# Reordering the step lists around the end of the first attention layer and the first feed-forward block

A Trainium2 kernel in raw Bass, reviewed for correctness before it was run.

## The reference

~~~python
import numpy as np
import jax
import jax.numpy as jnp
def _softmax(x, axis=-1):
    return jax.nn.softmax(x, axis=axis)
def _gelu(x):
    return jax.nn.gelu(x, approximate=True)
def _silu(x):
    return jax.nn.silu(x)
def _sigmoid(x):
    return jax.nn.sigmoid(x)
def _layernorm(x, axis=-1, eps=1e-05):
    m = jnp.mean(x, axis=axis, keepdims=True)
    v = jnp.var(x, axis=axis, keepdims=True)
    return (x - m) / jnp.sqrt(v + eps)
def _scatter_add(tgt, idx, src, axis=0):
    return tgt.at[idx].add(src)
def _segment_sum(src, seg, n):
    return jax.ops.segment_sum(src, seg, n)
kernel_name = 'mk_sandwich_d2_jaxref_r8_2c8213'
def setup_inputs(seed: int=0):
    np.random.seed(seed)
    _w = jnp.asarray
    def _L0_attn_setup():
        import jax, jax.numpy as jnp
        import numpy as np
        DIM = 256
        HEAD_DIM = 128
        NUM_HEADS = 16
        BATCH = 2
        SEQ = 256
        key = jax.random.key(seed)
        k1, k2, k3 = jax.random.split(key, 3)
        qkv_out = (NUM_HEADS + 2 * NUM_HEADS) * HEAD_DIM
        x = jax.random.normal(k1, (BATCH, SEQ, DIM), dtype=jnp.float32)
        w_qkv = jax.random.normal(k2, (qkv_out, DIM), dtype=jnp.float32) * (1.0 / np.sqrt(DIM))
        w_out = jax.random.normal(k3, (DIM, NUM_HEADS * HEAD_DIM), dtype=jnp.float32) * (1.0 / np.sqrt(NUM_HEADS * HEAD_DIM))
        return {'x': x, 'w_qkv': w_qkv, 'w_out': w_out}
    _L0_attn_in = _L0_attn_setup()
    def _L0_ffn_setup():
        import jax, jax.numpy as jnp
        import numpy as np
        D_MODEL = 256
        D_EXPERT = 1024
        EPS = 1e-08
        def ternary_quant(w):
            scale = jnp.mean(jnp.abs(w)) + EPS
            q = jnp.clip(jnp.round(w / scale), -1.0, 1.0) * scale
            return w + jax.lax.stop_gradient(q - w)
        key = jax.random.key(seed)
        k_x, k_up, k_gate, k_down = jax.random.split(key, 4)
        std_in = 1.0 / np.sqrt(D_MODEL)
        std_exp = 1.0 / np.sqrt(D_EXPERT)
        return {'x': jax.random.normal(k_x, (4, 256, D_MODEL), dtype=jnp.float32), 'W_up': jax.random.normal(k_up, (D_EXPERT, D_MODEL), dtype=jnp.float32) * std_in, 'W_gate': jax.random.normal(k_gate, (D_EXPERT, D_MODEL), dtype=jnp.float32) * std_in, 'W_down': jax.random.normal(k_down, (D_MODEL, D_EXPERT), dtype=jnp.float32) * std_exp}
    _L0_ffn_in = _L0_ffn_setup()
    def _L1_attn_setup():
        import jax, jax.numpy as jnp
        import numpy as np
        N_HEAD = 16
        W_SCALE = 0.02
        def _mla_forward(x, Wdq, Wuq, Wdkv, Wuk, Wuv, Wo):
            B, T, C = x.shape
            nh = N_HEAD
            hs = C // nh
            Lkv = Wdkv.shape[0]
            k_eff = (Wdq.T @ Wuq.T @ Wuk).reshape(nh, hs, Lkv)
            v_eff = (Wuv.T @ Wo.T).reshape(Lkv, nh, hs).transpose(1, 0, 2)
            c_kv = x @ Wdkv.T
            q = (x @ Wdq.T @ Wuq.T).reshape(B, T, nh, hs).transpose(0, 2, 1, 3)
            q_lat = jnp.einsum('bhtd,hdl->bhtl', q, k_eff)
            scores = jnp.einsum('bhtl,bsl->bhts', q_lat, c_kv) / jnp.sqrt(jnp.float32(hs))
            causal = jnp.tril(jnp.ones((T, T), dtype=bool))
            scores = jnp.where(causal[None, None, :, :], scores, jnp.finfo(scores.dtype).min)
            attn = jax.nn.softmax(scores, axis=-1)
            ctx = jnp.einsum('bhts,bsl->bhtl', attn, c_kv)
            y = jnp.einsum('bhtl,hld->bhtd', ctx, v_eff)
            y = y.transpose(0, 2, 1, 3).reshape(B, T, C)
            return (y, c_kv)
        def _reference_tuple_inner(x, Wdq, Wuq, Wdkv, Wuk, Wuv, Wo):
            y, updated_kv_cache = _mla_forward(x, Wdq, Wuq, Wdkv, Wuk, Wuv, Wo)
            return (y, updated_kv_cache)
        key = jax.random.key(seed)
        ks = jax.random.split(key, 7)
        B, T, C, Lq, Lkv = (2, 256, 256, 64, 64)
        x = jax.random.normal(ks[0], (B, T, C), dtype=jnp.float32)
        Wdq = jax.random.normal(ks[1], (Lq, C), dtype=jnp.float32) * W_SCALE
        Wuq = jax.random.normal(ks[2], (C, Lq), dtype=jnp.float32) * W_SCALE
        Wdkv = jax.random.normal(ks[3], (Lkv, C), dtype=jnp.float32) * W_SCALE
        Wuk = jax.random.normal(ks[4], (C, Lkv), dtype=jnp.float32) * W_SCALE
        Wuv = jax.random.normal(ks[5], (C, Lkv), dtype=jnp.float32) * W_SCALE
        Wo = jax.random.normal(ks[6], (C, C), dtype=jnp.float32) * W_SCALE
        return {'x': x, 'Wdq': Wdq, 'Wuq': Wuq, 'Wdkv': Wdkv, 'Wuk': Wuk, 'Wuv': Wuv, 'Wo': Wo}
    _L1_attn_in = _L1_attn_setup()
    def _L1_ffn_setup():
        import jax, jax.numpy as jnp
        import numpy as np
        HIDDEN = 256
        INTER = 688
        LUT_SIZE = 16
        def _ghost_linear(x, idx, lut):
            w = lut[idx]
            return jnp.einsum('bsh,oh->bso', x, w)
        key = jax.random.key(seed)
        k_x, k_lut, k_g, k_u, k_d = jax.random.split(key, 5)
        x = jax.random.normal(k_x, (2, 512, HIDDEN), dtype=jnp.float32)
        lut = jax.random.normal(k_lut, (LUT_SIZE,), dtype=jnp.float32) * 0.02
        gate_idx = jax.random.randint(k_g, (INTER, HIDDEN), 0, LUT_SIZE, dtype=jnp.int32)
        up_idx = jax.random.randint(k_u, (INTER, HIDDEN), 0, LUT_SIZE, dtype=jnp.int32)
        down_idx = jax.random.randint(k_d, (HIDDEN, INTER), 0, LUT_SIZE, dtype=jnp.int32)
        return {'x': x, 'lut': lut, 'gate_idx': gate_idx, 'up_idx': up_idx, 'down_idx': down_idx}
    _L1_ffn_in = _L1_ffn_setup()
    _d = {'L0_attn_x': _L0_attn_in['x'], 'L0_attn_w_qkv': _L0_attn_in['w_qkv'], 'L0_attn_w_out': _L0_attn_in['w_out'], 'L0_ffn_W_up': _L0_ffn_in['W_up'], 'L0_ffn_W_gate': _L0_ffn_in['W_gate'], 'L0_ffn_W_down': _L0_ffn_in['W_down'], 'L1_attn_Wdq': _L1_attn_in['Wdq'], 'L1_attn_Wuq': _L1_attn_in['Wuq'], 'L1_attn_Wdkv': _L1_attn_in['Wdkv'], 'L1_attn_Wuk': _L1_attn_in['Wuk'], 'L1_attn_Wuv': _L1_attn_in['Wuv'], 'L1_attn_Wo': _L1_attn_in['Wo'], 'L1_ffn_lut': _L1_ffn_in['lut'], 'L1_ffn_gate_idx': _L1_ffn_in['gate_idx'], 'L1_ffn_up_idx': _L1_ffn_in['up_idx'], 'L1_ffn_down_idx': _L1_ffn_in['down_idx']}
    _x0 = _d['L0_attn_x']
    _d['L0_attn_x'] = jax.random.normal(jax.random.fold_in(jax.random.key(seed), 1), (1, 1024, 256), dtype=_x0.dtype)
    del _x0
    return _d
def reference(L0_attn_x, L0_attn_w_qkv, L0_attn_w_out, L0_ffn_W_up, L0_ffn_W_gate, L0_ffn_W_down, L1_attn_Wdq, L1_attn_Wuq, L1_attn_Wdkv, L1_attn_Wuk, L1_attn_Wuv, L1_attn_Wo, L1_ffn_lut, L1_ffn_gate_idx, L1_ffn_up_idx, L1_ffn_down_idx):
    def _L0_attn_ref(x, w_qkv, w_out):
        import jax, jax.numpy as jnp
        import numpy as np
        DIM = 256
        HEAD_DIM = 128
        NUM_HEADS = 16
        BATCH = 2
        SEQ = 256
        B, S, _ = x.shape
        H, D = (NUM_HEADS, HEAD_DIM)
        qkv = (x @ w_qkv.T).reshape(B, S, 3 * H, D)
        q = qkv[:, :, :H]
        k = qkv[:, :, H:2 * H]
        v = qkv[:, :, 2 * H:]
        scale = 1.0 / jnp.sqrt(jnp.asarray(D, dtype=x.dtype))
        logits = jnp.einsum('bqhd,bkhd->bhqk', q, k) * scale
        weights = jax.nn.softmax(logits.astype(jnp.float32), axis=-1).astype(logits.dtype)
        combined = jnp.einsum('bhqk,bkhd->bqhd', weights, v).reshape(B, S, H * D)
        return combined @ w_out.T
    def _L0_ffn_ref(x, W_up, W_gate, W_down):
        import jax, jax.numpy as jnp
        import numpy as np
        D_MODEL = 256
        D_EXPERT = 1024
        EPS = 1e-08
        def ternary_quant(w):
            scale = jnp.mean(jnp.abs(w)) + EPS
            q = jnp.clip(jnp.round(w / scale), -1.0, 1.0) * scale
            return w + jax.lax.stop_gradient(q - w)
        wu = ternary_quant(W_up)
        wg = ternary_quant(W_gate)
        wd = ternary_quant(W_down)
        up = jnp.einsum('bsd,ed->bse', x, wu)
        gate = jnp.einsum('bsd,ed->bse', x, wg)
        hidden = jax.nn.silu(up) * gate
        return jnp.einsum('bse,de->bsd', hidden, wd)
    def _L1_attn_ref(x, Wdq, Wuq, Wdkv, Wuk, Wuv, Wo):
        import jax, jax.numpy as jnp
        import numpy as np
        N_HEAD = 16
        W_SCALE = 0.02
        def _mla_forward(x, Wdq, Wuq, Wdkv, Wuk, Wuv, Wo):
            B, T, C = x.shape
            nh = N_HEAD
            hs = C // nh
            Lkv = Wdkv.shape[0]
            k_eff = (Wdq.T @ Wuq.T @ Wuk).reshape(nh, hs, Lkv)
            v_eff = (Wuv.T @ Wo.T).reshape(Lkv, nh, hs).transpose(1, 0, 2)
            c_kv = x @ Wdkv.T
            q = (x @ Wdq.T @ Wuq.T).reshape(B, T, nh, hs).transpose(0, 2, 1, 3)
            q_lat = jnp.einsum('bhtd,hdl->bhtl', q, k_eff)
            scores = jnp.einsum('bhtl,bsl->bhts', q_lat, c_kv) / jnp.sqrt(jnp.float32(hs))
            causal = jnp.tril(jnp.ones((T, T), dtype=bool))
            scores = jnp.where(causal[None, None, :, :], scores, jnp.finfo(scores.dtype).min)
            attn = jax.nn.softmax(scores, axis=-1)
            ctx = jnp.einsum('bhts,bsl->bhtl', attn, c_kv)
            y = jnp.einsum('bhtl,hld->bhtd', ctx, v_eff)
            y = y.transpose(0, 2, 1, 3).reshape(B, T, C)
            return (y, c_kv)
        def _reference_tuple_inner(x, Wdq, Wuq, Wdkv, Wuk, Wuv, Wo):
            y, updated_kv_cache = _mla_forward(x, Wdq, Wuq, Wdkv, Wuk, Wuv, Wo)
            return (y, updated_kv_cache)
        return _reference_tuple_inner(x, Wdq, Wuq, Wdkv, Wuk, Wuv, Wo)[0]
    def _L1_ffn_ref(x, lut, gate_idx, up_idx, down_idx):
        import jax, jax.numpy as jnp
        import numpy as np
        HIDDEN = 256
        INTER = 688
        LUT_SIZE = 16
        def _ghost_linear(x, idx, lut):
            w = lut[idx]
            return jnp.einsum('bsh,oh->bso', x, w)
        gate = _ghost_linear(x, gate_idx, lut)
        up = _ghost_linear(x, up_idx, lut)
        h = jax.nn.silu(gate) * up
        return _ghost_linear(h, down_idx, lut)
    x = L0_attn_x
    x = x + _layernorm(_L0_attn_ref(_layernorm(x, axis=-1), L0_attn_w_qkv, L0_attn_w_out), axis=-1)
    x = x + _layernorm(_L0_ffn_ref(_layernorm(x, axis=-1), L0_ffn_W_up, L0_ffn_W_gate, L0_ffn_W_down), axis=-1)
    x = x + _layernorm(_L1_attn_ref(_layernorm(x, axis=-1), L1_attn_Wdq, L1_attn_Wuq, L1_attn_Wdkv, L1_attn_Wuk, L1_attn_Wuv, L1_attn_Wo), axis=-1)
    x = x + _layernorm(_L1_ffn_ref(_layernorm(x, axis=-1), L1_ffn_lut, L1_ffn_gate_idx, L1_ffn_up_idx, L1_ffn_down_idx), axis=-1)
    return x
_drawn_inputs = setup_inputs
def setup_inputs(seed=0):
    import zlib
    import numpy as np
    out = dict(_drawn_inputs(seed))
    spreads = {}
    factors = {'L1_attn_Wdq': 8.0, 'L1_attn_Wuq': 8.0, 'L1_attn_Wuk': 8.0}
    for name, (base, spread) in spreads.items():
        noise = np.random.default_rng([zlib.crc32(name.encode()), seed]).standard_normal(out[name].shape)
        drawn = base * np.exp(spread * noise) if base else spread * noise
        out[name] = jnp.asarray(drawn.astype(out[name].dtype))
    for name, factor in factors.items():
        out[name] = (out[name] * factor).astype(out[name].dtype)
    return out
~~~

## The kernel before

This version passed the check below.

Parts that the change does not touch are left out, as marked.

~~~python
from contextlib import ExitStack
import concourse.bass as bass
from concourse import mybir
F32 = mybir.dt.float32
F32R = mybir.dt.float32r
I32 = mybir.dt.int32
BF16 = mybir.dt.bfloat16
F16 = mybir.dt.float16
ALU = mybir.AluOpType
ACT = mybir.ActivationFunctionType
AX = mybir.AxisListType
P = 128
NT = 8
D = 256
H0 = 16
NU = 2 * H0
NE = 1024
NI = 688
NIP = 768
LN_EPS = 1e-5
Q_EPS = 1e-8
SCALE0 = 128.0 ** -0.5
NEG = -(2.0 ** 100)
E_UP = 2.0 ** 15
X_UP = 2.0 ** 11
NE_RING = 3
NWO = 3
NSB = 3
WB = 6
NA = 7
class Signal:
    def __init__(self, sem, ended, by, step=1):
        self.sem, self.ended, self.by, self.step, self.n, self.at = sem, ended, by, step, 0, {}
    def mark(self, *key):
        self.n += self.step
        self.at[key] = self.n
        if self.step == 1:
            self.ended[self.by] = (self.sem, self.n)
        return self.sem, self.n
    def __getitem__(self, key):
        return self.sem, self.at[key if isinstance(key, tuple) else (key,)]
    def __contains__(self, key):
        return (key if isinstance(key, tuple) else (key,)) in self.at
class Waits:
    def __init__(self, engine):
        self.engine, self.passed = engine, {}
    def wait_ge(self, sem, value):
        if self.passed.get(sem.name, 0) < value:
            self.passed[sem.name] = value
            self.engine.wait_ge(sem, value)
    def each(self, tokens):
        for token in tokens:
            if token is not None:
                self.wait_ge(*token)
def f32(ap):
    return ap.bitcast(F32)
def unit(u):
    return 2 * (u // 4) + u % 2, u % 4 // 2
def unit_of(h, half):
    return 4 * (h // 2) + 2 * half + h % 2
def cuts(w):
    if w <= 512:
        return [(0, max(w, 256))]
    return [(0, 384), (384, 256)] if w == 640 else [(0, 512), (512, w - 512)]
def merge(a, b):
    sa, sb = sum(c for c, f in a), sum(c for c, f in b)
    todo, done_a, done_b = [], 0.0, 0.0
    a, b = list(a), list(b)
    while a or b:
        if a and (not b or done_a * sb <= done_b * sa):
            done_a += a[0][0]
            todo.append(a.pop(0))
        else:
            done_b += b[0][0]
            todo.append(b.pop(0))
    return todo
def steps_of(todo):
    return [f for c, f in todo]
SEQ3 = [(k, 0) for k in range(4)] + [(k, 1) for k in range(8)]
def order_of_heads():
    tables = 7
    width = [("lut", t, v) for t in range(3) for v in range(16)]
    prep = []
    for m in range(3):
        others = [("tern_load", m)] + [("abs_sum", m, c) for c in range(4)] + [("threshold", m)]
        others += [("ternary", m, c) for c in range(4)]
        for step, n in zip(others, (4, 1, 1, 1, 2, 2, 1, 1, 1, 2)):
            prep += [step] + width[:n]
            del width[:n]
    prep += width
    prep += [("lut", t, v) for t in range(3, tables) for v in range(16)]
    def project(what, *at):
        return [(what, *at), (what + "_hi", *at), (what + "_lo", *at)]
    before = ("t0 t1 n0 n1 n2 n3 k0 K0 n4 n5 n6 T0 Q0 v0 n7 T1 X0 x0 y0 Q1 X1 y1 X2 y2 x1 x2 x3 e0 v1 h0 S0 M0 "
             "v2 y3 e1 X3 x4 S1 i0 v3 M1 X4 S2 v4 e2 l0 M2 i1 i2 y4 x5 M3 S3 X5 y5 h2 l2 l1 h1 X6 X7 e3 y6 y7 "
             "x7 x6").split()
    firsts = [("qk", 0, 1, 0), ("qk", 0, 0, 0), ("qk", 0, 1, 1), ("qk", 1, 1, 0), ("qk", 1, 0, 0), ("qk", 1, 1, 1),
              ("v", 0, 0), ("v", 0, 1)]
    todo = []
    for step in before:
        what, j = step[0], int(step[1])
        if what == "t":
            todo.append(("stats", 0, 1, 4 * j, 4))
        elif what == "n":
            todo.append(("norm_in", 0, j))
        elif what == "T":
            todo.append(("turn_in", 0, j))
        elif what == "k":
            todo.append(("square_wqk", j))
        elif what == "K":
            todo.append(("norm_wqk", j))
        elif what == "Q":
            todo.append(("split_wqk", j))
            todo.append(("load_wqk", j + 2))
        elif what == "v":
            todo.append((("square_wv", "norm_wv", "scale_wv", "turn_norm", "split_wv")[j], 0))
        elif what in "Xxy":
            todo.append(project(*firsts[j])["Xxy".index(what)])
        else:
            todo.append(({"S": "scores", "M": "max", "e": "exp", "i": "row_inv", "h": "cast_e", "l": "rest_e"}[what], 0, j))
    todo += [("load_wv", 2), ("split_wo", 0), ("load_wo", 1), ("square_wv", 2)]
    loads = []
    order = ("i3 f0 F0 h3 A7 M0 l3 S0 p0 e0 X0 x0 i0 h0 M1 e1 S1 x1 O0 y0 l0 S2 X1 o0 i1 p1 w1 y1 w0 h1 S3 M2 "
             "p4 A0 A1 X2 A2 A3 l1 p2 e2 x2 i2 A4 M3 A5 A6 h2 y2 l2 w2 p3 e3").split()
    last = ("f0 o0 w3 i3 A7 O0 L0 h3 l3 L1 F0 L2 L3 A0 L4 A1 A2 A3 w5 A4 L5 L6 L7 A5 A6 w4").split()
    end = ("F0 o0 A7 U0 f0 O0 O1 U1 o1").split()
    slots = ["p0", "p1", "p2", "p3", "p4"]
    out0 = [("norm_out", 1, t) for t in range(4)]
    in0 = [("norm_in", 1, t) for t in range(4)]
    beside = {"L0": [("stats", 1, 0, 0, 4)], "L1": out0[0:2], "L2": out0[2:4], "L3": [("stats", 1, 1, 0, 4)],
              "L4": in0[0:2], "L5": in0[2:4], "L6": [("silu_table", 0)], "L7": [("turn_in", 1, 0)],
              "w3": [("tern_wide", 0)], "w4": [("tern_wide", 1)], "w5": [("tern_wide", 2)],
              "U0": [("up_gate", 0, 0, 0)], "U1": [("up_gate", 0, 1, 0)]}
    weights = {(0, "w0"): [("norm_wv", 2)], (0, "w1"): [("scale_wv", 2), ("square_wqk", 2)],
               (0, "w2"): [("turn_norm", 2), ("split_wv", 2), ("norm_wqk", 2)],
               (1, "w0"): [("split_wqk", 2)], (1, "w2"): [("split_wo", 1)], (2, "w0"): [("split_wqk", 3)],
               (3, "w1"): [("split_wo", 2)], (3, "w2"): [("square_wv", 4)]}
    after = {"split_wqk": ("load_wqk", 2), "split_wv": ("load_wv", 2), "split_wo": ("load_wo", 1)}
    for u in range(NU + 1):
        g, r = u // 4, u % 4
        h2 = 2 * g
        proj = ([("qk", h2, 0, 1), ("v", h2, 2), ("v", h2, 3)],
                [("qk", h2 + 1, 0, 1), ("v", h2 + 2, 0), ("v", h2 + 2, 1)],
                [("qk", h2 + 2, 1, 0), ("qk", h2 + 2, 0, 0), ("qk", h2 + 2, 1, 1)],
                [("qk", h2 + 3, 1, 0), ("qk", h2 + 3, 0, 0), ("qk", h2 + 3, 1, 1)])[r]
        proj = [at for at in proj if at[1] < H0 and u < NU]
        for step in (order if u < NU - 1 else last if u < NU else end):
            what, j = step[0], int(step[1])
            if what in "SMe":
                todo.append(({"S": "scores", "M": "max", "e": "exp"}[what], u + 1, j))
            elif what in "ihl":
                todo.append(({"i": "row_inv", "h": "cast_e", "l": "rest_e"}[what], u if j == 3 else u + 1, j))
            elif what == "A" and j < NA:
                todo.append(("attend", u, j))
            elif what == "A" and u > 0:
                todo.append(("attend", u - 1, j))
            elif what in "fF" and u > 0:
                todo.append(({"f": "finish_hi", "F": "finish_lo"}[what], u - 1))
            elif what in "Oo" and r < 2 and g > 0:
                todo.append(({"O": "out_proj", "o": "out_add"}[what], g - 1, 1, j if u == NU else r))
            elif what in "Oo" and r >= 2:
                todo.append(({"O": "out_proj", "o": "out_add"}[what], g, 0, r - 2))
            elif what in "Xxy" and j < len(proj):
                todo.append(project(*proj[j])["Xxy".index(what)])
            if step == "l1":
                todo += loads
                loads = []
            for kind, ahead in weights.get((r, step), []):
                if h2 + ahead < H0:
                    todo.append((kind, h2 + ahead))
                    if kind in after and h2 + ahead + after[kind][1] < H0:
                        loads.append((after[kind][0], h2 + ahead + after[kind][1]))
            if step in slots and u > 0 and prep:
                left = len(slots) * (NU - 1 - u) - slots.index(step)
                n = -(-len(prep) // max(1, left))
                todo += prep[:n]
                del prep[:n]
            todo += beside.get(step, [])
    return todo + [("reuse", "heads")]
def hidden_steps(f, steps):
    todo, unsplit, early = [], [], {(0, 0, 0), (0, 1, 0), (1, 0, 0), (1, 1, 0)}
    second = False
    for step in steps:
        if step[0] == "hidden":
            e, half = step[1:]
            if (f, e, half) not in early:
                todo.append(("up_gate", f, e, half))
            todo.append(("hidden", f, e, half))
            unsplit.append((e, half))
            if half == 0 or second:
                while len(unsplit) > 1:
                    todo.append(("split_hidden", f, *unsplit.pop(0)))
        elif step[0] == "split":
            while unsplit:
                todo.append(("split_hidden", f, *unsplit.pop(0)))
        else:
            todo.append(step)
            second = second or step == ("down", f, 1)
    return todo
def order_of_ffn0():
    b1, b2 = 1, 2
    todo = [("stats", b1, 0, 4, 4), ("values_zero",), ("maxima_zero",), ("hidden", 0, 0), ("hidden", 1, 0)]
    todo += [("norm_out", b1, t) for t in range(4, 8)]
    todo += [("hidden", 2, 0), ("stats", b1, 1, 4, 4), ("hidden", 3, 0), ("split_q",), ("hidden", 4, 0)]
    todo += [("norm_in", b1, t) for t in range(4, 8)]
    todo += [("fold_b",), ("split_dw",), ("hidden", 5, 0), ("hidden", 6, 0), ("fold_k", 0), ("hidden", 7, 0),
             ("fold_k", 1), ("keys_zero", 3), ("split",), ("fold_v",), ("turn_in", b1, 1),
             ("down", 0, 0), ("down", 0, 1), ("hidden", 0, 1), ("stats", b2, 0, 0, 4), ("hidden", 1, 1)]
    todo += [("norm_out", b2, t) for t in range(4)]
    todo += [("hidden", 2, 1), ("stats", b2, 1, 0, 4), ("hidden", 3, 1), ("hidden", 4, 1), ("hidden", 5, 1)]
    todo += [("norm_in", b2, t) for t in range(4)]
    todo += [("hidden", 6, 1), ("turn_in", b2, 0), ("hidden", 7, 1), ("keys_zero", 0), ("keys_zero", 1),
             ("split",), ("point", "ffn0"), ("reuse", "ffn0")]
    return hidden_steps(0, todo)
def norms(what, b, t0, n):
    return [(what, b, t) for t in range(t0, t0 + n)]
def order_of_latent():
    def proj(p):
        return [(0.75 * (1 + which), ("project", p, which, half)) for half in range(2) for which in range(2)]
    def maxima(p):
        return [(0.1 + 0.001 * cuts(P * (i8 + 1))[part][1], ("row_max", 2 * p + hh, i8, part))
                for i8 in range(8) for part in range(1 + i8 // 4) for hh in range(2)]
    def shifts(p):
        return [(0.6, ("shift", p, half)) for half in range(2)]
    def ahead(g):
        if g == 3:
            return ([(0.5, ("split_gu", m)) for m in range(4)] + [(0.2, ("split_dn", e)) for e in range(6)])
        p = 2 * g + 2
        second = maxima(p + 1)
        second[1:1] = shifts(p)
        return maxima(p)[:12] + merge(maxima(p)[12:], proj(p + 1)) + second
    def cost3(i):
        k, half = SEQ3[i]
        return 0.2 + 0.1 * (4 * half + 4 - max(k, 4 * half))
    def behind(g):
        todo = []
        for k in range(10):
            if k < 8:
                todo += [(0.2 + 0.1 * (8 - k), ("weights", 4 * g + j, k)) for j in (0, 1)]
            if k == 1 and g > 0:
                todo.append((0.1, ("heads_out", g - 1, 1)))
            if k == 6:
                todo.append((0.1, ("heads_out", g, 0)))
            if k == 1:
                todo[4 - (g > 0):4 - (g > 0)] = shifts(2 * g + 1)
            if k == 7 and g < 2:
                todo += proj(2 * g + 4)
            if 1 <= k <= 8:
                todo += [(0.2 + 0.1 * (9 - k), ("weights", 4 * g + j, k - 1)) for j in (2, 3)]
            if k >= 2:
                todo.append((0.03, ("combine", g, k - 2)))
        return todo
    beside3 = {(6, 2): [("heads_out", 3, 0)], (7, 0): [("stats", 3, 0, 0, 4)],
               (8, 0): norms("norm_out", 3, 0, 4), (9, 0): [("stats", 3, 1, 0, 4)],
               (10, 0): norms("norm_in", 3, 0, 4), (11, 0): [("turn_in", 3, 0)]}
    def beside(i, place):
        return [(0.1 if n == 0 else 0.0, s) for n, s in enumerate(beside3.get((i, place), []))]
    def last_group():
        todo = []
        for i in range(14):
            if i < 12:
                todo += [(cost3(i), ("weights3", 12 + j, *SEQ3[i])) for j in (0, 1)]
            if i == 1:
                todo.append((0.1, ("heads_out", 2, 1)))
                todo[3:3] = shifts(7)
            todo += beside(i, 0)
            if 1 <= i <= 12:
                todo += [(cost3(i - 1), ("weights3", 12 + j, *SEQ3[i - 1])) for j in (2, 3)]
            todo += beside(i, 1)
            if i >= 2:
                todo.append((0.1, ("combine3", *SEQ3[i - 2])))
            todo += beside(i, 2)
        return todo
    low = steps_of([f for p in (0, 1) for f in maxima(p)[:8]])
    todo = [("down", 0, 2), ("down", 0, 3), ("stats", 2, 0, 4, 2), ("latent", 1, 0)]
    todo += norms("norm_out", 2, 4, 2)
    todo += [("point", "latent"), ("keys_zero", 2), ("stats", 2, 0, 6, 2), ("latent", 0, 0), ("stats", 2, 1, 4, 2)]
    todo += norms("norm_out", 2, 6, 2)
    todo += [("project", 0, 1, 0), ("project", 0, 0, 0)]
    todo += norms("norm_in", 2, 4, 2)
    todo += [("stats", 2, 1, 6, 2), ("project", 1, 1, 0), ("project", 1, 0, 0)]
    todo += low[0:8]
    todo += norms("norm_in", 2, 6, 2)
    todo += [("turn_in", 2, 1), ("reuse", "latent")]
    todo += low[8:16]
    todo += [("latent", 1, 1), ("latent", 0, 1)]
    todo += [("project", p, which, 1) for p in (0, 1) for which in (1, 0)]
    todo += [("after_down",)]
    todo += steps_of(merge([(1.0, ("values", t)) for t in range(8)], maxima(0)[8:] + shifts(0)))
    first = behind(0)
    todo += steps_of(merge(first[:4], merge(maxima(1)[8:], proj(2))))
    todo += steps_of(merge(first[4:], ahead(0)))
    for g in range(1, 4):
        todo += steps_of(merge(behind(g) if g < 3 else last_group(), ahead(g)))
    todo += [("silu_table", 1), ("up_gate", 1, 0, 0), ("heads_out", 3, 1), ("up_gate", 1, 1, 0), ("point", "ffn1"),
             ("stats", 3, 0, 4, 2), ("stats", 3, 0, 6, 2), ("reuse", "ffn1")]
    return todo
def order_of_ffn1():
    todo = [("hidden", 0, 0)] + norms("norm_out", 3, 4, 4) + [("hidden", 1, 0), ("stats", 3, 1, 4, 2),
            ("stats", 3, 1, 6, 2), ("hidden", 2, 0), ("hidden", 3, 0)] + norms("norm_in", 3, 4, 4)
    todo += [("hidden", 4, 0), ("turn_in", 3, 1), ("hidden", 5, 0), ("split",), ("hidden", 0, 1), ("hidden", 1, 1),
             ("down", 1, 0), ("down", 1, 1), ("hidden", 2, 1), ("stats", 4, 0, 0, 4), ("hidden", 3, 1),
             ("hidden", 4, 1)] + norms("norm_out", 4, 0, 4)
    todo += [("hidden", 5, 1), ("split",), ("down", 1, 2), ("stats", 4, 0, 4, 2)] + norms("norm_out", 4, 4, 2)
    todo += [("down", 1, 3), ("stats", 4, 0, 6, 1), ("norm_out", 4, 6), ("stats", 4, 0, 7, 1), ("norm_out", 4, 7)]
    return hidden_steps(1, todo)
def build(nc, a, out):
    with ExitStack() as top:
        ended = {}
        def signal(name, by, step=1):
            return Signal(top.enter_context(nc.semaphore(name)), ended, by, step)
        def landing(name):
            return signal(name, "DMA", 16)
        def sbuf(ctx, name, shape, dt=F32):
            return ctx.enter_context(nc.sbuf_tensor(name, shape, dt))
        ps = top.enter_context(nc.psum_tensor("ps", [P, 8, 512], F32))
        X = sbuf(top, "X", [P, NT, D])
        XN = sbuf(top, "XN", [P, NT, D])
        with ExitStack() as ctx:
            xh, xl = (sbuf(ctx, n, [P, 2, 1024], F16) for n in ("xh", "xl"))
        XH = sbuf(top, "XH", [P, 2, 1024], F32R)
        XL = sbuf(top, "XL", [P, 2, 1024], F32R)
        ident = sbuf(top, "ident", [P, P])
        QH, QL, KH, KL = (sbuf(top, n, [P, 2, 1024], F32R) for n in ("QH", "QL", "KH", "KL"))
        st = sbuf(top, "st", [P, 2, NT, 6])
        mv = sbuf(top, "mv", [P, 2, NT, 2])
        rs = sbuf(top, "rs", [P, 2, NT])
        ve = sbuf(top, "ve", [P, 2, NT])
        nm = sbuf(top, "nm", [P, 2, NT])
        nb = sbuf(top, "nb", [P, 2, NT])
        mhalf = sbuf(top, "mhalf", [P, NT])
        tern = sbuf(top, "tern", [P, 3, 2048], BF16)
        tsc = sbuf(top, "tsc", [P, 16])
# ... lines 334 to 337 left out
        with ExitStack() as ctx:
            VH, VL = (sbuf(ctx, n, [P, 2, NT, 256], F16) for n in ("VH", "VL"))
# ... lines 340 to 352 left out
            EP = sbuf(ctx, "EP", [P, NE_RING, 2, 1024], F16)
            ET16 = sbuf(ctx, "ET16", [P, 2, 16, 512], F16)
            OH, OL = (sbuf(ctx, n, [P, 4, 512], F32R) for n in ("OH", "OL"))
# ... lines 356 to 361 left out
        QW = [sbuf(top, f"QW{i}", [P, 1024], F32R) for i in range(2)]
        KW = [sbuf(top, f"KW{i}", [P, 1024], F32R) for i in range(2)]
        VW = [sbuf(top, f"VW{i}", [P, 512], F32R) for i in range(2)]
        DW = [[sbuf(top, f"DW{m}{i}", [P, 2, P], F32R) for i in range(2)] for m in range(2)]
        pat = sbuf(top, "pat", [P, 16])
        CS = [sbuf(top, f"CS{m}", [P, 1024], F32R) for m in range(2)]
        VX = sbuf(top, "VX", [P, NT, 512])
        NM = sbuf(top, "NM", [P, 2, NT, P])
# ... lines 370 to 372 left out
        with ExitStack() as ctx:
# ... lines 374 to 378 left out
            B2 = sbuf(ctx, "B2", [64, P])
            ffn0_tiles = ffn_tiles(ctx, "f0", 8)
        with ExitStack() as ctx:
            Q2B = sbuf(ctx, "Q2", [P, 2, 1024], F32R)
# ... lines 383 to 385 left out
            ET = sbuf(ctx, "ET", [P, 10, 1024])
# ... lines 387 to 390 left out
        YS = tern[:, 1, :].bitcast(F32)
        R2 = tern[:, 2, :].bitcast(F32).rearrange("p (a n) -> p a n", a=2)
        TU = [t[:, :, :].rearrange("p a n -> p (a n)") for t in (QH, QL, KH)]
        raw = wgu[:, :, :].rearrange("p a n -> p (a n)")
        vx4 = VX[:, :, :].rearrange("p t (h c) -> p t h c", h=16)
        KT = [QH, QL, KH, KL]
        Q2 = [XL[:, 0, :], XL[:, 1, :], Q2B[:, 0, :], Q2B[:, 1, :]]
        OB = ps[:, 7, :]
        YB = ps[:, 6:8, :].rearrange("p a n -> p (a n)")
        SI, HF, HH, HL = zip(ffn0_tiles, ffn1_tiles)
        SCALES = [(tsc[:, 0:1], tsc[:, 1:2], tsc[:, 2:3]), (1.0, 1.0, 1.0)]
        NTILE = [8, 6]
        GU = [QW[0], QW[1], KW[0], KW[1]]
        GL = [KT[m // 2][:, m % 2, :] for m in range(4)]
        DN = [CS[e // 4][:, e % 4 * D:e % 4 * D + D] for e in range(6)]
        DL = [VW[e // 2][:, e % 2 * D:e % 2 * D + D] for e in range(4)]
# ... lines 407 to 416 left out
        TABLES = [(wdn[:, 2 * c:2 * c + 2, :].rearrange("p a n -> p (a n)"),
# ... lines 418 to 484 left out
        BANK = {}
        POINT = {}
        POOL_DONE = {}
        free_work, free_scores, free_ring = [None] * 2, [None] * NSB, [None] * 6
        last_taken, attending = [0, 0], False
        OB_FREE = {}
# ... lines 491 to 557 left out
        SUMS = {}
        for step in HEADS:
# ... lines 560 to 624 left out
            elif what == "finish_lo":
                o_lo.mark(*at)
            elif what == "out_proj":
                o_projected.mark(*at)
            elif what == "out_add":
                o_added.mark(*at)
            elif what == "tern_load":
# ... lines 632 to 656 left out
        for step in HEADS:
# ... lines 658 to 679 left out
            elif what == "turn_norm":
                take_work(step, v_unit[at])
            elif what == "out_proj":
                take_work(step, o_added[at])
            elif what == "threshold":
# ... lines 685 to 690 left out
        TERN_WIDE = [tern_wide(m) for m in (2, 0, 1)]
# ... lines 692 to 699 left out
        def mark_ffn(what, *at):
# ... lines 701 to 713 left out
            elif what == "split_hidden":
                h_hi.mark(*at)
                hf_free[at[0], BANK[("up_gate", *at)][0]] = h_lo.mark(*at)
            elif what == "down":
                downed.mark(*at, 0)
                downed.mark(*at, 1)
# ... lines 720 to 726 left out
        for step in FFN0:
# ... lines 728 to 731 left out
            if what == "turn_in":
                turn_in_banks(take_single, *at)
            elif what == "fold_b":
                folded.mark("b")
                take_single(step, fold_hi.mark("b"))
            elif what in ("fold_k", "fold_v"):
                folded.mark(*step)
                fold_hi.mark(*step)
                take_single(step, fold_lo.mark(*step))
            elif what == "split_q":
                dq_hi.mark("q")
                dq_lo.mark("q")
            elif what == "split_dw":
                for m in range(2):
                    dq_hi.mark(m)
                    dq_lo.mark(m)
            elif what in ("values_zero", "maxima_zero"):
                zeroed.mark(what)
                if what == "maxima_zero":
                    zeroed.mark("ones")
            elif what == "keys_zero":
                POINT[step] = ended["PE"]
                zeroed.mark("keys", *at, 0)
# ... lines 755 to 768 left out
        for step in LATENT:
            what, at = step[0], step[1:]
            POOL_DONE[step] = ended["POOL"]
            if mark_norms(*step):
                continue
            if what == "down":
                downed.mark(*at, 0)
                downed.mark(*at, 1)
                take_single(step, f_out.mark(*at))
            elif what == "turn_in":
                turn_in_banks(take_ring, *at)
            elif what == "keys_zero":
                POINT[step] = ended["PE"]
                zeroed.mark("keys", *at, 0)
# ... lines 783 to 817 left out
            elif what == "weights":
# ... lines 819 to 822 left out
                for c, n in cuts(1024 - P * k):
                    weighed.mark(h, k, c)
                    take_ring((*step, c), weight_exped.mark(h, k, c))
                    weighed.at[h, k, "last"] = weighed.n
                    weight_exped.at[h, k, "last"] = weight_exped.n
                    if c == 0:
                        masked.mark(h, k)
# ... lines 830 to 894 left out
        def downed_tile(t):
            i = BANK["down", 1, t // 2][0]
            return ps[:, 0 if t == 7 else 6 + i, t % 2 * D:t % 2 * D + D]
        def up_products(f, e, cs):
# ... lines 899 to 961 left out
        def _(e):
            w = Waits(e)
            def three(dst, lh, ll, rh, rl, first, last):
                e.matmul(dst, lh, rh, start=first, stop=False)
                e.matmul(dst, lh, rl, start=False, stop=False)
                return e.matmul(dst, ll, rh, start=False, stop=last)
            def turn_in(b, half, bank_of):
                for k in range(2):
# ... lines 970 to 977 left out
            def up_gate(b, f, n, half):
# ... lines 979 to 982 left out
                for o, pairs in up_products(f, n, slice(half * 512, half * 512 + 512)):
# ... lines 984 to 986 left out
                    mm.then_inc(uped.sem, 1)
            def down(f, j):
                i, freed = BANK["down", f, j]
                bank = ps[:, 6 + i, :]
                w.each([freed])
# ... lines 992 to 1002 left out
            for step in HEADS:
# ... lines 1004 to 1068 left out
                elif what == "attend":
# ... lines 1070 to 1079 left out
                    mm.then_inc(attended.sem, 1)
                elif what == "out_proj":
                    g, half, c = at
                    i, freed = BANK[step]
# ... lines 1084 to 1104 left out
            for step in FFN0:
# ... lines 1106 to 1108 left out
                elif what == "up_gate":
                    up_gate(1, *at)
                elif what == "down":
                    down(*at)
                elif what == "fold_b":
                    i, freed = BANK[step]
                    w.each([freed, *L1_IN])
                    for k in range(2):
                        mm = e.matmul(ps[0:64, 6 + i, 0:P], wu[:, k, :], wk[:, k, :], start=k == 0, stop=k == 1)
                    mm.then_inc(folded.sem, 1)
                elif what == "fold_k":
                    c, = at
                    i, freed = BANK[step]
                    w.each([freed])
                    w.wait_ge(*fold_hi["b"])
                    e.matmul(ps[:, 6 + i, :], B2[:, :], wq_r[:, c * 512:c * 512 + 512],
                             start=True, stop=True).then_inc(folded.sem, 1)
                elif what == "fold_v":
                    i, freed = BANK[step]
                    w.each([freed])
# ... lines 1129 to 1131 left out
            for step in LATENT:
                what, at = step[0], step[1:]
                if what == "down":
                    down(*at)
                elif what == "turn_in":
                    turn_in(*at, 0)
# ... lines 1138 to 1152 left out
                elif what == "values":
# ... lines 1154 to 1156 left out
                    w.wait_ge(*c_split[1, t // 4])
                    w.wait_ge(*fold_lo["fold_v"])
                    for q in range(2):
                        mm = e.matmul(ps[:, i, :], CS[1][:, t * P:t * P + P], VW[q][:, :], start=q == 0, stop=q == 1)
                    mm.then_inc(valued.sem, 1)
                elif what == "project":
# ... lines 1163 to 1169 left out
                    else:
                        w.wait_ge(*fold_lo["fold_k", p // 4])
                    for q in range(2):
                        mm = e.matmul(ps[:, i, :], (QW, KW)[which][q][:, p * P:p * P + P], CS[which][:, cs],
# ... lines 1174 to 1207 left out
                elif what == "combine":
                    g, k = at
                    w.wait_ge(*v_set[k])
                    for half in range(2):
# ... lines 1212 to 1215 left out
                        for j in range(4):
                            h = 4 * g + j
                            w.wait_ge(*masked[h, k])
                            w.wait_ge(*weight_exped[h, k, "last"])
                            e.matmul(YB[32 * j:32 * j + 32, q0:q1], VX[:, k, 32 * h:32 * h + 32],
                                     ET[:, ET_OF[h, k][0], q0 - P * k:q1 - P * k], start=k == 0,
# ... lines 1222 to 1256 left out
            for step in FFN1:
# ... lines 1258 to 1260 left out
                elif what == "up_gate":
                    up_gate(3, *at)
                elif what == "down":
                    down(*at)
        @block.scalar
        def _(e):
# ... lines 1267 to 1290 left out
            def split_hidden(f, n, half):
# ... lines 1292 to 1295 left out
                e.copy(HH[f][:, n, :], HF[f][:, r, :]).then_inc(h_hi.sem, 1)
            def down(f, j):
                i = BANK["down", f, j][0]
                w.wait_ge(*downed[f, j, 1])
                e.mul(XN[:, 2 * j:2 * j + 2, :], ps[:, 6 + i, :].rearrange("p (i n) -> p i n", i=2),
# ... lines 1301 to 1393 left out
            for step in FFN0:
# ... lines 1395 to 1403 left out
                elif what == "split_hidden":
                    split_hidden(*at)
                elif what == "down":
                    down(*at)
                elif what == "fold_b":
                    w.wait_ge(*folded["b"])
                    e.copy(B2[:, :], ps[0:64, 6 + BANK[step][0], 0:P]).then_inc(fold_hi.sem, 1)
                elif what == "fold_k":
                    c, = at
                    w.wait_ge(*folded[step])
                    e.mul(KW[0][:, c * 512:c * 512 + 512], ps[:, 6 + BANK[step][0], :], 0.25).then_inc(fold_hi.sem, 1)
                elif what == "fold_v":
                    w.wait_ge(*folded[step])
                    e.copy(VW[0][:, :], ps[:, 6 + BANK[step][0], :]).then_inc(fold_hi.sem, 1)
                elif what == "reuse":
                    w.each(POINT["ffn0"].values())
            for step in LATENT:
# ... lines 1421 to 1425 left out
                elif what == "turn_in":
                    turn_in(*at, 0)
                elif what == "down":
                    down(*at)
                elif what == "reuse":
                    w.each(POINT[at[0]].values())
# ... lines 1432 to 1500 left out
        def _(e):
# ... lines 1502 to 1553 left out
            for step in HEADS:
# ... lines 1555 to 1598 left out
                elif what == "rest_e":
# ... lines 1600 to 1602 left out
                    e.scalar_tensor_tensor(out=EP[:, n % NE_RING, 1, :], in0=SB(u, j),
                                           scalar=rinv[:, c:c + 1], in1=EP[:, n % NE_RING, 0, :], op0=ALU.mult,
                                           op1=ALU.subtract).then_inc(e_lo.sem, 1)
                elif what == "out_add":
                    g, half, c = at
                    t = 4 * half + 2 * c
                    src = ps[:, WB + BANK["out_proj", g, half, c][0], :].rearrange("p (i n) -> p i n", i=2)
                    w.wait_ge(*o_projected[at])
                    if g == 0:
# ... lines 1612 to 1703 left out
                elif what == "tern_wide" and at[0] > 0:
                    w.wait_ge(*scored[NU - 1, 3])
                    e.tensor_copy(TU[at[0]], tern[:, at[0], :]).then_inc(tern_wide_v.sem, 1)
                elif what == "reuse":
                    w.each(POINT["heads"].values())
            for step in FFN0:
# ... lines 1710 to 1718 left out
                elif what == "split_hidden":
                    split_hidden(*at)
                elif what == "fold_k":
                    cs = slice(at[0] * 512, at[0] * 512 + 512)
                    w.wait_ge(*fold_hi[step])
                    e.scalar_tensor_tensor(out=KW[1][:, cs], in0=ps[:, 6 + BANK[step][0], :], scalar=0.25,
                                           in1=f32(KW[0][:, cs]), op0=ALU.mult,
                                           op1=ALU.subtract).then_inc(fold_lo.sem, 1)
                elif what == "fold_v":
                    w.wait_ge(*fold_hi[step])
                    e.tensor_tensor(VW[1][:, :], ps[:, 6 + BANK[step][0], :], f32(VW[0][:, :]),
# ... lines 1730 to 1732 left out
            for step in LATENT:
# ... lines 1734 to 1769 left out
                elif what == "row_max":
                    h, i8, part = at
                    p, hh, wide = h // 2, h % 2, P * (i8 + 1)
                    c, n = cuts(wide)[part]
                    last = part == len(cuts(wide)) - 1
                    n = min(n, wide - c)
                    m0, col = 1024 - wide + c, 48 + 64 * hh
# ... lines 1777 to 1785 left out
                    e.tensor_tensor_reduce(src, src, mask[:, m0:m0 + n], 1.0, -3.0e38 if part == 0 else half,
                                           ALU.add, ALU.max,
                                           NM[:, p % 2, i8, col:col + 1] if last else half).then_inc(row_maxed.sem, 1)
                elif what == "shift":
                    p, half = at
                    cs = slice(512 * half, 512 * half + 512)
                    w.wait_ge(*m_turned[p, half])
                    if p >= 4:
                        w.wait_ge(*weighed[2 * p - 8, 7, "last"])
                        w.wait_ge(*weighed[2 * p - 7, 7, "last"])
                    e.tensor_tensor(Q2[p % 4][:, cs], f32(QT(p)[:, cs]), ps[:, BANK[step][0], :],
                                    ALU.subtract).then_inc(q_shifted.sem, 1)
# ... lines 1798 to 1840 left out
        def _(e):
            w = Waits(e)
            def stats(b, o, t0, n):
# ... lines 1844 to 1853 left out
                e.tensor_tensor(nb[:, o, ts], nm[:, o, ts], rs[:, o, ts], ALU.mult).then_inc(ln_shift.sem, 1)
            def keys_zero(step, i):
                w.wait_ge(*POINT[step])
                if i == 3:
                    w.wait_ge(*fold_lo["fold_k", 1])
                w.wait_ge(*POOL_DONE[step])
                for hh in range(2):
# ... lines 1861 to 1868 left out
            for step in HEADS:
# ... lines 1870 to 1940 left out
                elif what == "tern_wide" and at[0] == 0:
                    w.wait_ge(*scored[NU - 1, 3])
                    e.tensor_copy(TU[0], tern[:, 0, :]).then_inc(tern_wide_g.sem, 1)
                elif what == "reuse":
                    w.each(POINT["heads"].values())
            for step in FFN0:
# ... lines 1947 to 1951 left out
                elif what == "maxima_zero":
                    e.memset(NM[:, :, :, :], 0.0).then_inc(zeroed.sem, 1)
                    w.wait_ge(*zeroed["values_zero"])
                    e.memset(vx4[:, :, :, 0], 1.0).then_inc(zeroed.sem, 1)
                elif what == "keys_zero":
                    keys_zero(step, *at)
                elif what == "split_q":
                    w.each(L1_IN)
                    e.tensor_copy(QW[0][:, :], wu_r).then_inc(dq_hi.sem, 1)
                    w.wait_ge(*dq_hi["q"])
                    e.tensor_tensor(QW[1][:, :], wu_r, f32(QW[0][:, :]), ALU.subtract).then_inc(dq_lo.sem, 1)
                elif what == "split_dw":
                    for m in range(2):
                        w.each(L1_IN)
# ... lines 1966 to 1971 left out
            for step in LATENT:
                what, at = step[0], step[1:]
                if what == "stats":
                    stats(*at)
                elif what == "keys_zero":
                    keys_zero(step, *at)
                elif what == "reuse":
                    w.each(POINT[at[0]].values())
                elif what == "project" and at[0] > 0 and at[1] == 1:
# ... lines 1981 to 1984 left out
                    for hh in range(2):
# ... lines 1986 to 1988 left out
                        if p > 3:
                            w.wait_ge(*weighed[2 * p + hh - 8, 7, "last"])
                        else:
                            w.wait_ge(*zeroed["keys", p, 1])
# ... lines 1993 to 2008 left out
                elif what == "split_gu":
                    m, = at
                    for h in range(8, 12):
                        w.wait_ge(*weighed[h, 7, "last"])
                    e.memset(f32(GL[m][:, NI:NIP]), 0.0).then_inc(gu_zero_g.sem, 1)
            for step in FFN1:
# ... lines 2015 to 2071 left out
def kernel(**inputs):
# ... lines 2073 to 2079 left out
    for name, v in laid.items():
        arrays[f"in_{name}"] = v
        aps[name] = nc.dram_tensor(f"in_{name}", v.shape, _mybir.dt.from_np(v.dtype), kind="ExternalInput").ap()
    out = nc.dram_tensor("out_0", (1, 1024, 256), F32, kind="ExternalOutput").ap()
# ... lines 2084 to 2087 left out
~~~

## The change

The change moves work in the shared step lists so that the engines have less idle time between the last attention heads and the first feed-forward block. The output projection for the first half's last chunk moves into unit 30. The silu table load and the ternary widenings are placed elsewhere in unit 31, and the transposition of the normalised input moves behind the last `attend`. In the feed-forward block, `turn_in` comes earlier and the fold steps are interleaved with the down projections.

~~~diff
--- before.py
+++ after.py
@@ -121,10 +121,13 @@
     todo += [("load_wv", 2), ("split_wo", 0), ("load_wo", 1), ("square_wv", 2)]
     loads = []
     order = ("i3 f0 F0 h3 A7 M0 l3 S0 p0 e0 X0 x0 i0 h0 M1 e1 S1 x1 O0 y0 l0 S2 X1 o0 i1 p1 w1 y1 w0 h1 S3 M2 "
              "p4 A0 A1 X2 A2 A3 l1 p2 e2 x2 i2 A4 M3 A5 A6 h2 y2 l2 w2 p3 e3").split()
-    last = ("f0 o0 w3 i3 A7 O0 L0 h3 l3 L1 F0 L2 L3 A0 L4 A1 A2 A3 w5 A4 L5 L6 L7 A5 A6 w4").split()
-    end = ("F0 o0 A7 U0 f0 O0 O1 U1 o1").split()
+    at = order.index("S3") + 1
+    last_but_one = order[:at] + ["O1"] + order[at:]
+    last = ("i3 h3 o0 L0 w3 l3 A7 f0 L1 L2 L6 L3 F0 w4 A0 L4 A1 A2 A3 A4 L5 A5 A6 w5").split()
+    end = ("F0 o0 A7 L7 U0 f0 O0 O1 U1 o1").split()
+    orders = {NU - 2: last_but_one, NU - 1: last, NU: end}
     slots = ["p0", "p1", "p2", "p3", "p4"]
     out0 = [("norm_out", 1, t) for t in range(4)]
     in0 = [("norm_in", 1, t) for t in range(4)]
     beside = {"L0": [("stats", 1, 0, 0, 4)], "L1": out0[0:2], "L2": out0[2:4], "L3": [("stats", 1, 1, 0, 4)],
@@ -143,9 +146,9 @@
                 [("qk", h2 + 1, 0, 1), ("v", h2 + 2, 0), ("v", h2 + 2, 1)],
                 [("qk", h2 + 2, 1, 0), ("qk", h2 + 2, 0, 0), ("qk", h2 + 2, 1, 1)],
                 [("qk", h2 + 3, 1, 0), ("qk", h2 + 3, 0, 0), ("qk", h2 + 3, 1, 1)])[r]
         proj = [at for at in proj if at[1] < H0 and u < NU]
-        for step in (order if u < NU - 1 else last if u < NU else end):
+        for step in orders.get(u, order):
             what, j = step[0], int(step[1])
             if what in "SMe":
                 todo.append(({"S": "scores", "M": "max", "e": "exp"}[what], u + 1, j))
             elif what in "ihl":
@@ -158,9 +161,9 @@
                 todo.append(({"f": "finish_hi", "F": "finish_lo"}[what], u - 1))
             elif what in "Oo" and r < 2 and g > 0:
                 todo.append(({"O": "out_proj", "o": "out_add"}[what], g - 1, 1, j if u == NU else r))
             elif what in "Oo" and r >= 2:
-                todo.append(({"O": "out_proj", "o": "out_add"}[what], g, 0, r - 2))
+                todo.append(({"O": "out_proj", "o": "out_add"}[what], g, 0, 1 if j else r - 2))
             elif what in "Xxy" and j < len(proj):
                 todo.append(project(*proj[j])["Xxy".index(what)])
             if step == "l1":
                 todo += loads
@@ -202,11 +205,10 @@
     todo = [("stats", b1, 0, 4, 4), ("values_zero",), ("maxima_zero",), ("hidden", 0, 0), ("hidden", 1, 0)]
     todo += [("norm_out", b1, t) for t in range(4, 8)]
     todo += [("hidden", 2, 0), ("stats", b1, 1, 4, 4), ("hidden", 3, 0), ("split_q",), ("hidden", 4, 0)]
     todo += [("norm_in", b1, t) for t in range(4, 8)]
-    todo += [("fold_b",), ("split_dw",), ("hidden", 5, 0), ("hidden", 6, 0), ("fold_k", 0), ("hidden", 7, 0),
-             ("fold_k", 1), ("keys_zero", 3), ("split",), ("fold_v",), ("turn_in", b1, 1),
-             ("down", 0, 0), ("down", 0, 1), ("hidden", 0, 1), ("stats", b2, 0, 0, 4), ("hidden", 1, 1)]
+    todo += [("split_dw",), ("hidden", 5, 0), ("hidden", 6, 0), ("turn_in", b1, 1), ("hidden", 7, 0), ("fold_b",),
+             ("split",), ("down", 0, 0), ("fold_k", 0), ("down", 0, 1), ("fold_k", 1), ("keys_zero", 3), ("fold_v",), ("hidden", 0, 1), ("stats", b2, 0, 0, 4), ("hidden", 1, 1)]
     todo += [("norm_out", b2, t) for t in range(4)]
     todo += [("hidden", 2, 1), ("stats", b2, 1, 0, 4), ("hidden", 3, 1), ("hidden", 4, 1), ("hidden", 5, 1)]
     todo += [("norm_in", b2, t) for t in range(4)]
     todo += [("hidden", 6, 1), ("turn_in", b2, 0), ("hidden", 7, 1), ("keys_zero", 0), ("keys_zero", 1),
~~~

## The check

The check is the build for the chip, then a run in the instruction-level simulator with its race detector on. The run must end, and the outputs must be finite and agree with the reference within bounds. The ways it can end:

A. it passes
B. a data race: two accesses to the same memory (SBUF, PSUM or DRAM) that nothing orders, a PSUM bank conflict among them
C. a semaphore race: a wait that different increments can meet, or an increment or clear that is not ordered with a wait and can change what the wait sees
D. deadlock or hang: instructions wait on each other for ever, whether the build finds the cycle, the simulator stops, or the run times out
E. NaN or inf turns up in an output or on the way
F. wrong values: finite, but they differ from the reference by more than the check allows
G. a read of memory that was never written or still holds another tile's data, or an access out of bounds
H. the build refuses the kernel: no space, an operand or instruction that the hardware rules do not allow, or a check of the builder such as low-precision accumulation
I. the chip stops the program with an error

## The review, before the run

Every compute engine walks the same lists in order, with counted semaphores between engines. A list in which every producer precedes its consumer, and every bank's or buffer's release precedes the step that waits for it, cannot deadlock. The places to examine are those where a consumer stands before its producer.

**Step generation.** At u=30 (g=7, r=2), `O0` gives `out_proj(7,0,0)` and the inserted `O1` gives `out_proj(7,0,1)`. At u=31, `o0` gives `out_add(7,0,1)`. Each appears once. At u=32, `j if u == NU` yields chunks 0 and 1 of half 1. The reuse of the name `at` is harmless because the comprehension has its own scope.

**O1 in unit 30.** It needs units 28 and 29 finished, and `f0 F0` near the start of unit 30 does that. Its bank comes from `take_work(step, o_added[at])`. If it shares the attend bank, `attend(30,0)` waits for the vector engine's `o0` in unit 31. The vector steps before that need scores and exps of unit 31, not `attend(30,0)`. This can be slow but is not a cycle.

**Unit 31.** `A7` now precedes `f0`, and `f0` precedes `F0`. The exps of unit 31 are all in unit 30's list, so loading the silu table earlier harms none of them.

**Ternary widening.** The vector engine now widens m=1 before m=2. The mark for m=1 is count 1. The mark for m=2 is count 2. This is safe, but the hidden lines must confirm it.

**FFN0.** `turn_in(1,1)` still follows `norm_in` 4–7. `fold_b` precedes both `fold_k` steps, and `keys_zero 3` still follows `fold_k 1`. `split` still precedes `down 0 0`. Producers precede consumers throughout.

**The `end` list, trusted least.** It reads `F0 o0 A7 L7 U0 f0 O0 O1 U1 o1`. Here `F0` precedes `f0`, and `o0` precedes `O0`. This was tolerable while nothing else on the vector engine had to feed the tensor engine before `O0`. `L7`, which is `("turn_in", 1, 0)`, now stands in that window.

- Tensor engine: `attend(31,7)`, the `turn_in` transposes, `up_gate(0,0,0)`, then `out_proj(7,1,0)`.
- Scalar engine: the high part of `turn_in`, then `finish_hi(31)`.
- Vector engine: `finish_lo(31)`, `out_add(7,1,0)`, then the low part of `turn_in`, then `out_add(7,1,1)`.

The vector code for `turn_in` is left out, but the low part is the PSUM transpose minus its rounded copy. The same pattern appears in `fold_k` and `fold_v`, where the scalar engine makes the high part and the vector engine subtracts. The Trainium skill's "PSUM — Partial Sum Buffer" page rules out GpSimd, which cannot read PSUM.

The transposes and the scalar copy complete, then `finish_hi` and `finish_lo`. The vector engine then stops in `out_add` at `w.wait_ge(*o_projected[at])` for (7,1,0). Only `out_proj(7,1,0)` supplies that increment, and on the tensor engine it stands behind `up_gate(0,0,0)`. That step reads `XH` and `XL` of half 0, so it must wait for the vector engine's `XL`, which stands behind the blocked `out_add`. The cycle is closed: `o0` → `O0` → `U0` → vector part of `L7` → `o0`. More buffers or different counts would not open it.

In the old lists `L7` stood in unit 31, before `o0` of `end`, so `XL` was already issued. Only a low part made off the vector engine would escape, and nothing shown suggests one.

**Numerics and bounds.** No arithmetic, shape or dtype changes.

Chances: A 7%, B 3%, C 2%, D 84%, E 0.5%, F 1%, G 1%, H 1%, I 0.5%.

Forecast: D.

## The result

The version deadlocked.

~~~text
DeadlockException: Deadlock detected!
simulate(): machine quiescent with 20 timeline(s) still parked — deadlock:
  core 0 I-11377: parked on SemWait { wait: SyncWait { sync_type: semaphore, id: 170, ant_name: Some("o_added"), wait_mode: sem_ge_imm, wait_value: Some(32), wait_reg: None }, receive_overhead_ns: 8 }
  core 0 I-3681: parked on DeviceAcquire { device: Engine { engine: PE, component: WAIT_STAGE }, role: OTHER, parts: DeviceParts { mask: 65535, mode: 0 } }
  core 0 I-3681: parked on SemWait { wait: SyncWait { sync_type: semaphore, id: 168, ant_name: Some("o_lo"), wait_mode: sem_ge_imm, wait_value: Some(32), wait_reg: None }, receive_overhead_ns: 29 }
  core 0 I-3682: parked on DeviceAcquire { device: Engine { engine: PE, component: WAIT_STAGE }, role: OTHER, parts: DeviceParts { mask: 65535, mode: 0 } }
  core 0 I-3683: parked on DeviceAcquire { device: Engine { engine: PE, component: WAIT_STAGE }, role: OTHER, parts: DeviceParts { mask: 65535, mode: 0 } }
  core 0 I-3684: parked on DeviceAcquire { device: Engine { engine: PE, component: WAIT_STAGE }, role: OTHER, parts: DeviceParts { mask: 65535, mode: 0 } }
  core 0 I-3687: parked on DeviceAcquire { device: Engine { engine: PE, component: WAIT_STAGE }, role: OTHER, parts: DeviceParts { mask: 65535, mode: 0 } }
  core 0 I-419: parked on SemWait { wait: SyncWait { sync_type: semaphore, id: 170, ant_name: Some("o_added"), wait_mode: sem_ge_imm, wait_value: Some(32), wait_reg: None }, receive_overhead_ns: 0 }
  core 0 I-6909: parked on SemWait { wait: SyncWait { sync_type: semaphore, id: 135, ant_name: Some("x_turned"), wait_mode: sem_ge_imm, wait_value: Some(6), wait_reg: None }, receive_overhead_ns: 8 }
  core 0 I-6911: parked on DeviceAcquire { device: Engine { engine: Activation, component: WAIT_STAGE }, role: OTHER, parts: DeviceParts { mask: 65535, mode: 0 } }
  core 0 I-6914: parked on DeviceAcquire { device: Engine { engine: Activation, component: WAIT_STAGE }, role: OTHER, parts: DeviceParts { mask: 65535, mode: 0 } }
  core 0 I-9681: parked on SemWait { wait: SyncWait { sync_type: semaphore, id: 164, ant_name: Some("o_hi"), wait_mode: sem_ge_imm, wait_value: Some(32), wait_reg: None }, receive_overhead_ns: 7 }
  core 0 I-9683: parked on DeviceAcquire { device: Engine { engine: DVE, component: WAIT_STAGE }, role: OTHER, parts: DeviceParts { mask: 65535, mode: 0 } }
  core 0 I-9685: parked on DeviceAcquire { device: Engine { engine: DVE, component: WAIT_STAGE }, role: OTHER, parts: DeviceParts { mask: 65535, mode: 0 } }
[cut]
~~~

## The repair

A later version passed the same check. Against the failing version:

~~~diff
--- before.py
+++ after.py
@@ -119,19 +119,19 @@
         else:
             todo.append(({"S": "scores", "M": "max", "e": "exp", "i": "row_inv", "h": "cast_e", "l": "rest_e"}[what], 0, j))
     todo += [("load_wv", 2), ("split_wo", 0), ("load_wo", 1), ("square_wv", 2)]
     loads = []
     order = ("i3 f0 F0 h3 A7 M0 l3 S0 p0 e0 X0 x0 i0 h0 M1 e1 S1 x1 O0 y0 l0 S2 X1 o0 i1 p1 w1 y1 w0 h1 S3 M2 "
              "p4 A0 A1 X2 A2 A3 l1 p2 e2 x2 i2 A4 M3 A5 A6 h2 y2 l2 w2 p3 e3").split()
     at = order.index("S3") + 1
     last_but_one = order[:at] + ["O1"] + order[at:]
     last = ("i3 h3 o0 L0 w3 l3 A7 f0 L1 L2 L6 L3 F0 w4 A0 L4 A1 A2 A3 A4 L5 A5 A6 w5").split()
-    end = ("F0 o0 A7 L7 U0 f0 O0 O1 U1 o1").split()
+    end = ("A7 L7 U0 f0 F0 o0 O0 O1 U1 o1").split()
     orders = {NU - 2: last_but_one, NU - 1: last, NU: end}
     slots = ["p0", "p1", "p2", "p3", "p4"]
     out0 = [("norm_out", 1, t) for t in range(4)]
     in0 = [("norm_in", 1, t) for t in range(4)]
     beside = {"L0": [("stats", 1, 0, 0, 4)], "L1": out0[0:2], "L2": out0[2:4], "L3": [("stats", 1, 1, 0, 4)],
               "L4": in0[0:2], "L5": in0[2:4], "L6": [("silu_table", 0)], "L7": [("turn_in", 1, 0)],
               "w3": [("tern_wide", 0)], "w4": [("tern_wide", 1)], "w5": [("tern_wide", 2)],
               "U0": [("up_gate", 0, 0, 0)], "U1": [("up_gate", 0, 1, 0)]}
     weights = {(0, "w0"): [("norm_wv", 2)], (0, "w1"): [("scale_wv", 2), ("square_wqk", 2)],
~~~

## Why

The fault is in `end = ("F0 o0 A7 L7 U0 f0 O0 O1 U1 o1").split()`, together with taking `L7` out of `last`. It puts `("turn_in", 1, 0)` after `attend(31, 7)`, after `finish_lo(31)` in the list, and before `finish_hi(31)`.

**What the parked waits are.**

- `finish_hi` and `finish_lo` are listed for units 0 to 31, so `o_hi` 32 and `o_lo` 32 belong to unit 31.
- `x_turned` 6 fits two marks per `turn_in`: four from the two halves of the first layer, then 5 and 6 from `L7`.
- `o_added` 32 is 8 groups times 2 halves times 2 chunks, so it is `out_add(7, 1, 1)`, the closing `o1`.

**Code order on each engine at the end of the list.**

- Tensor engine: `attend(31, 7)`, `turn_in(1, 0)`, `up_gate(0, 0, 0)`, `out_proj(7, 1, 0)`. I-3681 is parked on `o_lo` 32. `x_turned` 6 has not arrived, and `attend(31, 7)` feeds the sum that unit 31's finish reads. So this wait lies inside `turn_in`, before its second mark.
- Scalar engine: its part of `turn_in`, then `finish_hi(31)`. It is parked on `x_turned` 6 (I-6909, with I-6911 and I-6914 queued on Activation).
- Vector engine: `finish_lo(31)`, then `out_add(7, 1, 0)`, then any part of `turn_in`. It is parked on `o_hi` 32 (I-9681, with I-9683 and I-9685 queued on DVE).

The cycle is therefore `turn_in` on the tensor engine, waiting for `finish_lo(31)`, waiting for `finish_hi(31)`, which is queued behind the scalar part of the same `turn_in`. The two waits on `o_added` 32 lie downstream of it.

**Why a transpose waits for `o_lo`.** The working banks are `ps[:, WB + ...]` with `WB = 6`, and `free_work = [None] * 2` makes them banks 6 and 7. Bank 7 is also `OB = ps[:, 7, :]`, which by its name and `OB_FREE` is the attend accumulator. With `L7` planned after `F0`, a `turn_in` bank evidently became bank 7, free only after `finish_lo(31)`. In the old `last`, `L7` stood between `A4` and `A5`, while unit 31 was still accumulating, so bank 7 was not on offer.

**The repair.** One line changes: `end = ("A7 L7 U0 f0 F0 o0 O0 O1 U1 o1").split()`. The order on the tensor engine (`A7 L7 U0 O0 O1 U1`) and on the scalar engine (`L7 f0`) stays the same. Had `turn_in` still waited for `o_lo` 32, the same three engines would still block each other. Since this version passed, the wait must have gone. The likely reason, not shown in the printed lines, is that the walk over the list that hands out banks no longer offers bank 7 to `L7`, because `F0` now comes later.

The move of `F0` and `o0` also puts the vector part of `turn_in`, if there is one, ahead of `finish_lo(31)` and `out_add(7, 1, 0)`. This is a cure: the cyclic need is gone, and the edit only reorders steps; it deletes no line that waits.

`last_but_one`, `orders`, `1 if j else r - 2`, the new `last` and the FFN0 reordering are kept as they were in the version that passed, so none of them causes the failure by itself. The new `last` shares in it only in that `L7` was taken out of it.

**Not settled.** The allocation lines are left out above, so the role of bank 7 is inferred from the wait and from the repair. That the first transposes of `L7` got through is suggested only by the scalar engine waiting for 6 and not 5. Whether moving `F0` alone would suffice was not run.

## On a chip

The fault would hang a chip as well: each of the three waits needs an increment from an engine that is itself stopped in the ring. This rests on the tool message and on the Trainium skill's "Debugging Trainium Hangs" page, which lists an unsatisfiable set of semaphore waits among the causes of a hang; no chip run is shown.

## The review in hindsight

The letter was right, and so were the list `end` and the step `L7` as the new element. What decided it was writing out the three engine orders around that step.

The cycle it drew is not the one that stopped the run. It states: "The transposes and the scalar copy complete, then `finish_hi` and `finish_lo`." That was assumed. The run shows the tensor engine halted inside `turn_in` on `o_lo` 32, and the vector engine halted on `o_hi` 32, before it reached `out_add(7, 1, 0)`. The sentence "More buffers or different counts would not open it" concerns that other cycle, which was never reached; whether it exists is not settled by the run.

The clue was visible: `OB = ps[:, 7, :]`, `WB = 6` and `free_work = [None] * 2` put the attend accumulator among the two working banks. The review asked that question for `O1` ("If it shares the attend bank") but did not ask it for `L7`, which newly stood after `A7` and `F0`. The allocator itself is left out above, so the exact wait could not be read.

## What to carry to other kernels

When a shared step list drives both the order on each engine and a plan of PSUM banks, moving one step can change which bank another step gets and what it waits for, even on engines whose own order stays the same. After each move, work out again the bank of every step around it, moved or not, and the release that step waits for. Then check that no engine needed for that release has its own part of the waiting step queued ahead of the work the release needs. Pay most attention to steps moved past the end of an accumulation whose bank is also lent out as working space.
